# A change to a kernel

A Trainium2 kernel in raw Bass for eight cores. Each change is traced through the code before it is run; then its result is given, and at the end why.

## The inputs

From the reference program:

~~~python
kernel_name = 'mk_seq_postln_d1_jaxref_1024_4a6212'
def setup_inputs(seed: int = 0):
    np.random.seed(seed)
    _w = jnp.asarray
    def _L0_attn_setup():
        import jax, jax.numpy as jnp
        import numpy as np
        import math
        D_MODEL = 1024
        EMB = 1024
        key = jax.random.key(seed)
        ks = jax.random.split(key, 9)
        s = 1.0 / math.sqrt(EMB)
        x = jax.random.normal(ks[0], (4, 2048, EMB), dtype=jnp.float32)
        W1 = jax.random.uniform(ks[1], (EMB, EMB), minval=-s, maxval=s)
        b1 = jax.random.uniform(ks[2], (EMB,), minval=-s, maxval=s)
        W2 = jax.random.uniform(ks[3], (EMB, EMB), minval=-s, maxval=s)
        b2 = jax.random.uniform(ks[4], (EMB,), minval=-s, maxval=s)
        W3 = jax.random.uniform(ks[5], (EMB, EMB), minval=-s, maxval=s)
        b3 = jax.random.uniform(ks[6], (EMB,), minval=-s, maxval=s)
        W4 = jax.random.uniform(ks[7], (EMB, EMB), minval=-s, maxval=s)
        b4 = jax.random.uniform(ks[8], (EMB,), minval=-s, maxval=s)
        return {'x': x, 'W1': W1, 'b1': b1, 'W2': W2, 'b2': b2, 'W3': W3, 'b3': b3, 'W4': W4, 'b4': b4}
    _L0_attn_in = _L0_attn_setup()
    def _L0_ffn_setup():
        import jax, jax.numpy as jnp
        import numpy as np
        EPS = 1e-08
        key = jax.random.key(seed)
        kx, kw = jax.random.split(key)
        x = jax.random.normal(kx, (8, 4096, 1024), dtype=jnp.float32)
        weight = jax.random.normal(kw, (1024, 1024), dtype=jnp.float32) * (1.0 / np.sqrt(1024))
        return {'x': x, 'weight': weight}
    _L0_ffn_in = _L0_ffn_setup()
    _d = {
        "L0_attn_x": _L0_attn_in["x"],
        "L0_attn_W1": _L0_attn_in["W1"],
        "L0_attn_b1": _L0_attn_in["b1"],
        "L0_attn_W2": _L0_attn_in["W2"],
        "L0_attn_b2": _L0_attn_in["b2"],
        "L0_attn_W3": _L0_attn_in["W3"],
        "L0_attn_b3": _L0_attn_in["b3"],
        "L0_attn_W4": _L0_attn_in["W4"],
        "L0_attn_b4": _L0_attn_in["b4"],
        "L0_ffn_weight": _L0_ffn_in["weight"],
    }
    _x0 = _d["L0_attn_x"]
    _d["L0_attn_x"] = jax.random.normal(jax.random.fold_in(jax.random.key(seed), 1), (16, 4096, 1024), dtype=_x0.dtype)
    del _x0
    return _d
~~~

## The kernel

This version passes the check below. Parts that the changes do not touch are left out, as marked.

~~~python
import numpy as np
import ml_dtypes
from contextlib import ExitStack
import concourse.bass as bass
import concourse.mybir as mybir
from concourse.bass_utils import run_bass_kernel_spmd
from concourse.alu_op_type import AluOpType
F32 = mybir.dt.float32
BF16 = mybir.dt.bfloat16
FP8 = mybir.dt.float8e4
AX = mybir.AxisListType.X
AF = mybir.ActivationFunctionType
ADD, SUB, MUL = AluOpType.add, AluOpType.subtract, AluOpType.mult
MAXO, MINO = AluOpType.max, AluOpType.min
C1 = float(3 << 22)
NEG_BIG = -3.0e38
INV32 = 0.03125
INV127 = float(np.float32(1.0) / np.float32(127.0))
INVN = float(np.float32(1.0) / np.float32(1048576.0))
EPS_LN = 1e-5
EPS_Q = 1e-8
# ... lines 22 to 28 stand in the diff
    def ext(name, shape, dt=F32):
        return nc.dram_tensor(name, shape, dt, kind="ExternalInput").ap()
    def scratch(name, shape, dt):
        return nc.dram_tensor(name, shape, dt, kind="Internal").ap()
    xt = ext("xt", [B * S, D])
    xf = ext("xf", [B * D, S])
    w1t, w2t, w3t, w4 = (ext("w1t", [D, D]), ext("w2t", [D, D]),
                         ext("w3t", [D, D]), ext("w4", [D, D]))
    wt = ext("wt", [D, D])
    b1h, b2h, b3h = ext("b1h", [128, 8]), ext("b2h", [128, 8]), ext("b3h", [128, 8])
    b4h = ext("b4h", [128, D])
    out = nc.dram_tensor("out", [B * S, D], F32, kind="ExternalOutput").ap()
    qts = scratch("qts", [B * 8 * 128, S], BF16)
    abh = scratch("abh", [128, 8 * D], BF16)
    wvh = scratch("wvh", [128, 8 * D], BF16)
    ctx = ExitStack()
    with ctx:
        def sem(name):
            return ctx.enter_context(nc.semaphore(name))
        def sems(name, n):
            return [sem("%s%d" % (name, i)) for i in range(n)]
        def sb(name, shape, dt=F32, c=ctx):
            return c.enter_context(nc.sbuf_tensor(name, shape, dt))
        const_ld, b4_ld = sem("const_ld"), sem("b4_ld")
        w12_ld, w2b_ld = sems("w12_ld", 4), sems("w2b_ld", 4)
        w3_ld, w4_ld = sem("w3_ld"), sem("w4_ld")
        x_ld = sems("x_ld", 8)
        wt_ld = sems("wt_ld", 2)
        a_st, wv_st = sem("a_st"), sem("wv_st")
        a_ld, wv_ld = sem("a_ld"), sem("wv_ld")
        q_st = sems("q_st", 8)
        qt_ld, res_ld = sems("qt_ld", 2), sems("res_ld", 2)
        pt_ld, aqt_ld = sems("pt_ld", 4), sem("aqt_ld")
        o_st = sems("o_st", 2)
        fold_mm, foldv_mm = sem("fold_mm"), sem("foldv_mm")
        bias_mm, wmean_mm = sem("bias_mm"), sem("wmean_mm")
        p_mm, s_mm, pv_mm, ffn_mm = sem("p_mm"), sem("s_mm"), sem("pv_mm"), sem("ffn_mm")
        v_step = sem("v_step")
        vecs_dv, c_dv, bo_dv = sem("vecs_dv"), sem("c_dv"), sem("bo_dv")
        fodd_ev = sem("fodd_ev")
        wrow_dv, wq_dv = sem("wrow_dv"), sem("wq_dv")
        v_ev, s_ev, negm_dv = sem("v_ev"), sem("s_ev"), sem("negm_dv")
        bn1_dv, nmr_dv, aq_dv = sem("bn1_dv"), sem("nmr_dv"), sem("aq_dv")
        o_ev, f_ev, bn2_dv, out_dv = (sem("o_ev"), sem("f_ev"), sem("bn2_dv"),
                                      sem("out_dv"))
# ... lines 74 to 79 stand in the diff
        fold_ev, foldv_ev, u_ac, wabs_ac = (sem("fold_ev"), sem("foldv_ev"),
                                            sem("u_ac"), sem("wabs_ac"))
# ... lines 82 to 96 stand in the diff
        dotb = sb("dotb", [128, 1])
        epsln = sb("epsln", [128, 1])
        wscv, rws = sb("wscv", [128, 1]), sb("rws", [128, 1])
# ... lines 100 to 107 stand in the diff
            AS = sb("AS", [128, 12, TBW], BF16, c1)
            Wv = sb("Wv", [128, 8, D], BF16, c1)
            bob = sb("bob", [128, D], F32, c1)
        with ExitStack() as c2:
            scor = sb("scor", [128, S], F32, c2)
            Pb = sb("Pb", [128, S], BF16, c2)
            PT = sb("PT", [128, NST, 128], BF16, c2)
            attn = sb("attn", [128, D], F32, c2)
            x1b = [sb("x1_%d" % i, [128, D], F32, c2) for i in range(2)]
        ps = ctx.enter_context(nc.psum_tensor("ps", [128, 8, TBW], F32))
        QTr = [VP[:, 4 * r:4 * r + 4, :].rearrange("p a (z t) -> p (a z) t", z=2)
               for r in range(4)]
        XS = [[Wv[:, 2 * i:2 * i + 2, :].rearrange("p a (z t) -> p (a z) t", z=2)
               for i in range(4)],
              [VP[:, 16 + 2 * i:18 + 2 * i, :].rearrange("p a (z t) -> p (a z) t", z=2)
               for i in range(4)]]
        S1, S2, S4, S3 = (AS[:, 0:4, :], AS[:, 4:8, :], AS[:, 8:12, :], A[:, 0:4, TBW:D])
        p1b = [r2b[0][:, 0:TBW], r2b[0][:, TBW:D]]
# ... lines 126 to 131 stand in the diff
        b2rep = aqT
        b3rep = aqb[:].rearrange("p (c m) -> p c m", c=8)
        def tensor(e):
            for p in range(4):
                e.wait_ge(w12_ld[p], 32)
                for eb in range(8):
                    for c in (2 * p, 2 * p + 1):
                        mm = e.matmul(ps[:, eb, :], w1s[:, c, eb * 128:(eb + 1) * 128],
                                      w2s[:, c, 0:TBW], start=(c == 0), stop=(c == 7),
                                      skip_group_check=True)
                    if p == 3:
                        mm.then_inc(fold_mm, 1)
            for p in range(4):
                e.wait_ge(w2b_ld[p], 16)
                for eb in range(8):
# ... lines 147 to 150 left out
                    for c in (2 * p, 2 * p + 1):
                        mm = e.matmul(ps[:, eb, :], w1s[:, c, eb * 128:(eb + 1) * 128],
                                      w2s[:, c, TBW:D], start=(c == 0), stop=(c == 7),
                                      skip_group_check=True)
# ... lines 155 to 192 left out
            def proj_q7(b, g):
# ... lines 194 to 201 left out
                def product(bank, left, right, start, stop):
                    for c in range(4):
                        mm = e.matmul(ps[:, bank, :], left(c), right(c),
                                      start=(start and c == 0), stop=(stop and c == 3),
                                      skip_group_check=True)
                    mm.then_inc(w_mm, 1)
# ... lines 208 to 240 left out
                e.wait_ge(t_dv, 5 * P + 4)
                for i in range(2):
                    if g > 0:
                        e.wait_ge(w_dv, 10 * (G - 1) + 9 + i)
                    elif i == 0:
                        e.wait_ge(q_ev, NQP * (b + 1) - 1)
                    product(BKC[i], lambda c: S1[:, c, mc[i]], lambda c: T1[:, c, :],
                            True, False)
                e.wait_ge(t_dv, 5 * P + 5)
                for i in range(2):
                    e.wait_ge(w_dv, 10 * G + 3 + i)
                    product(BKB[i], lambda c: A[:, 4 + c, md[i]], lambda c: T4[:, c, :],
                            False, True)
                for i in range(2):
                    e.wait_ge(w_dv, 10 * G + 5 + i)
                    product(BKC[i], lambda c: S4[:, c, mc[i]],
                            lambda c: xT[:, 4 + c, c1], False, True)
# ... lines 258 to 265 stand in the diff
                            e.wait_ge(w_dv, 10 * NWG * (b + 1) - 3)
                        elif j == 2:
                            e.wait_ge(w_dv, 10 * NWG * (b + 1) - 1)
                        elif j == 3:
                            e.wait_ge(w_dv, 10 * NWG * (b + 1) - 2)
                        else:
                            e.wait_ge(v_ev, n - 3)
                        t0 = k * TBW + t4 * 128
                        for c in range(8):
                            mm = e.matmul(ps[:, n % 4, :], xT[:, c, t0:t0 + 128],
# ... lines 276 to 287 stand in the diff
                    mm = e.matmul(ps[:, j % 4, :], qtt[:, i % 2, c, :],
                                  xT[:, c, j * TBW:(j + 1) * TBW],
                                  start=(c == 0), stop=(c == 7))
                mm.then_inc(s_mm, 1)
            def ffn(F):
                e.wait_ge(aqt_ld, 16 * (F + 1))
                if F == 0:
                    e.wait_ge(wq_dv, 8)
                else:
                    e.wait_ge(f_ev, F)
                for h in range(2):
                    for c in range(8):
                        mm = e.matmul(ps[:, 6 + h, :], aqT[:, c, :],
                                      wqT[:, c, h * TBW:(h + 1) * TBW],
                                      start=(c == 0), stop=(c == 7))
                    mm.then_inc(ffn_mm, 1)
            def attend(E_):
                if E_ > 0:
                    e.wait_ge(o_ev, E_ * 2)
                for h in range(2):
                    for q in range(4):
                        if h == 0:
                            e.wait_ge(pt_ld[q], 16 * (E_ + 1))
                        for c in range(q * 8, q * 8 + 8):
                            mm = e.matmul(ps[:, 4 + h, :], PT[:, c, :],
# ... lines 313 to 340 left out
            for b in range(B):
# ... lines 342 to 346 left out
                if b == 0:
                    e.wait_ge(w3_ld, 16)
                    e.wait_ge(w4_ld, 16)
                    for n in range(16):
                        if n == 0:
                            e.wait_ge(w_ac, 4 * NWG)
                        elif n == 1:
                            e.wait_ge(w_dv, 10 * NWG)
                        elif n >= 4:
                            e.wait_ge(foldv_ev, n - 3)
                        eb, h = n // 2, n % 2
                        for c in range(8):
                            mm = e.matmul(ps[:, 4 + n % 4, :],
                                          w3s[:, c, eb * 128:(eb + 1) * 128],
                                          w4s[:, c, h * TBW:(h + 1) * TBW],
                                          start=(c == 0), stop=(c == 7))
                        mm.then_inc(foldv_mm, 1)
                    for h in range(2):
                        e.wait_ge(foldv_ev, 13 + h)
                        for c in range(8):
                            mm = e.matmul(ps[:, 4 + h, :], b3rep[:, c, :],
                                          w4s[:, c, h * TBW:(h + 1) * TBW],
                                          start=(c == 0), stop=(c == 7))
                        mm.then_inc(bias_mm, 1)
# ... lines 371 to 382 stand in the diff
                        scores(b, it, j)
                    if it >= 3:
                        ffn(T0 + it - 3)
# ... lines 386 to 389 left out
                if b + 1 == B:
# ... lines 391 to 401 left out
        def vector(e):
            steps = [0]
            def step(ins):
                steps[0] += 1
                ins.then_inc(v_step, 1)
# ... lines 407 to 473 left out
            def q_out7(b, g):
# ... lines 475 to 513 left out
                e.wait_ge(q_st[u1], 16 * (K1 // 4))
                for i in range(2):
                    e.wait_ge(w_mm, 14 * G + 13 + i)
                    e.wait_ge(w_dv, 10 * G + 1 + i)
                    e.scalar_tensor_tensor(out=QTr[(k0 + 1) % 4][:, ms[i], :],
                                           in0=ps[:, BKC[i], :],
                                           scalar=cb[:, ms[i]:ms[i] + 1], op0=ADD,
                                           in1=r6b[i], op1=ADD).then_inc(w_dv, 1)
            def q_out(k):
                for fb in range(8):
# ... lines 524 to 528 left out
                        a_sums(0, fb // 2 - 1)
                    if k == 1 and fb >= 4:
                        x_sums(0, 0, fb - 4)
                    e.wait_ge(p_mm, n + 1)
# ... lines 533 to 560 stand in the diff
                return stats[:, n:n + w]
            def scores_out(T, jp):
                if jp == 0 and T > 0:
                    e.wait_ge(exp_ac, T)
                e.wait_ge(s_mm, T * 8 + jp * 2 + 2)
                e.tensor_scalar(
                    out=scor[:, jp * 1024:(jp + 1) * 1024],
                    in0=ps[:, (jp * 2) % 4:(jp * 2) % 4 + 2, :],
                    scalar1=1.0, scalar2=NEG_BIG, op0=MUL, op1=MAXO,
                    accum_out=col(64 * (T % 2) + jp)).then_inc(s_ev, 1)
# ... lines 571 to 580 stand in the diff
                s2 = 64 * (Q % 2)
                e.wait_ge(v_step, bn1_at[Q])
                e.bn_aggr(out=col(s2 + 24, 2), in_=col(s2 + 12, 12)).then_inc(bn1_dv, 1)
                e.wait_ge(rstd1_ac, Q + 1)
                step(e.tensor_reduce(out=col(s2 + 58), in_=col(s2 + 54, 2),
                                     axis=AX, op=MAXO))
                step(e.tensor_reduce(out=col(s2 + 59), in_=col(s2 + 56, 2),
                                     axis=AX, op=MINO))
                e.wait_ge(v_step, steps[0])
                step(e.tensor_scalar(out=col(s2 + 60, 2), in0=col(s2 + 58, 2),
                                     scalar1=col(s2 + 24), scalar2=None, op0=SUB))
                e.wait_ge(v_step, steps[0])
                step(e.tensor_reduce(out=col(s2 + 62), in_=col(s2 + 60, 2),
                                     axis=AX, op=MAXO, apply_absolute_value=True))
                e.wait_ge(v_step, steps[0])
# ... lines 596 to 598 left out
                e.wait_ge(v_step, steps[0])
# ... lines 600 to 653 left out
            def norm2(F):
# ... lines 655 to 658 left out
                e.wait_ge(v_step, steps[0])
                e.bn_aggr(out=col(s3 + 48, 2), in_=col(s3 + 36, 12)).then_inc(bn2_dv, 1)
                e.wait_ge(rstd2_ac, F + 1)
                step(e.scalar_tensor_tensor(out=col(s3 + 53), in0=col(s3 + 48),
                                            scalar=-1.0, op0=MUL,
                                            in1=col(s3 + 52), op1=MUL))
                e.wait_ge(v_step, steps[0])
                e.tensor_scalar(out=x1f[:], in0=x1f[:], scalar1=col(s3 + 52),
                                scalar2=col(s3 + 53), op0=MUL,
                                op1=ADD).then_inc(out_dv, 1)
            def attn_out(E_, after_q):
                s1 = 64 * (E_ % 2)
# ... lines 671 to 676 stand in the diff
                    hs = slice(h * TBW, (h + 1) * TBW)
                    e.wait_ge(pv_mm, E_ * 8 + h * 4 + 4)
                    e.scalar_tensor_tensor(out=attn[:, hs], in0=ps[:, 4 + h, :],
                                           scalar=col(s1 + 11), op0=MUL,
                                           in1=r2b[E_ % 2][:, hs],
                                           op1=ADD).then_inc(o_ev, 1)
                    e.wait_ge(o_ev, E_ * 2 + h + 1)
                    step(e.tensor_reduce(out=col(s1 + 54 + h), in_=attn[:, hs],
                                         axis=AX, op=MAXO))
                    step(e.tensor_reduce(out=col(s1 + 56 + h), in_=attn[:, hs],
                                         axis=AX, op=MINO))
                    step(e.bn_stats(out=col(s1 + 12 + 6 * h, 6), in_=attn[:, hs]))
                bn1_at[E_] = steps[0]
            def last_quant():
                Q = B * NST - 1
                s2 = 64 * (Q % 2)
                e.wait_ge(v_step, nmq_at[Q])
# ... lines 694 to 749 left out
            for b in range(B):
# ... lines 751 to 757 left out
                if b > 0:
                    for which in range(4):
                        x_sums(b, 0, which)
                a_sums(b, 3)
                for g in range(NWG):
                    q_out7(b, g)
                if b == 0:
                    e.wait_ge(b4_ld, 16)
                    for h in range(2):
                        e.wait_ge(bias_mm, 4 + h)
                        hs = slice(h * TBW, (h + 1) * TBW)
# ... lines 769 to 790 stand in the diff
                    scores_out(T, 0)
                    scores_out(T, 1)
                    row_term(T)
# ... lines 794 to 829 left out
        def scalar(e):
            steps = [0]
            def step(ins):
                steps[0] += 1
                ins.then_inc(a_step, 1)
            for n in range(0, 16, 2):
                e.wait_ge(fold_mm, n + 1)
                h, eb = n // 8, n % 8
                e.activation(out=A[:, eb, h * TBW:(h + 1) * TBW], in_=ps[:, eb, :],
                             func=AF.Identity, bias=0.0, scale=1.0).then_inc(fold_ev, 1)
            for h in range(2):
                e.wait_ge(bias_mm, 2 + h)
                e.activation(out=ub[:, h * TBW:(h + 1) * TBW], in_=ps[:, 5 + h, :],
                             func=AF.Identity, bias=0.0, scale=1.0).then_inc(u_ac, 1)
            def q_out7(b, g):
                G, k0 = b * NWG + g, 2 + 2 * (g // 2)
                K0 = b * NTB + k0
                for i in range(2):
                    e.wait_ge(w_mm, 14 * G + 1 + i)
                    if G > 0:
                        e.wait_ge(w_dv, 10 * (G - 1) + 7 + i)
                    e.activation(out=p1b[i], in_=ps[:, BKA[i], :], func=AF.Identity,
                                 bias=0.0, scale=1.0).then_inc(w_ac, 1)
                e.wait_ge(q_st[(k0 % 4) * 2], 16 * (K0 // 4))
                for i in range(2):
                    m = 2 * (g % 2) + i
                    e.wait_ge(w_mm, 14 * G + 5 + i)
# ... lines 857 to 876 stand in the diff
                s2 = 64 * (Q % 2)
                e.wait_ge(bn1_dv, Q + 1)
                step(e.activation(out=col(s2 + 27), in_=col(s2 + 25), func=AF.Ln,
                                  bias=epsln[:], scale=1.0))
                e.wait_ge(a_step, steps[0])
                e.activation(out=col(s2 + 28), in_=col(s2 + 27), func=AF.Exp,
                             bias=0.0, scale=-0.5).then_inc(rstd1_ac, 1)
# ... lines 884 to 887 left out
                e.activation(out=x1b[Q % 2][:], in_=attn[:], func=AF.Identity,
                             scale=col(s2 + 28), bias=col(s2 + 29)).then_inc(x1_ac, 1)
            def expo(T):
                s0 = 64 * (T % 2)
# ... lines 892 to 895 left out
                e.activation(out=Pb[:], in_=scor[:], func=AF.Exp, scale=INV32,
                             bias=col(s0 + 9), accum_out=col(s0 + 10)).then_inc(exp_ac, 1)
# ... lines 898 to 914 left out
            def last_tiles():
# ... lines 916 to 926 left out
                e.activation(out=x1L, in_=attn[:], func=AF.Identity,
                             scale=col(s2 + 28), bias=col(s2 + 29)).then_inc(x1_ac, 1)
                norm2(L - 2)
                norm2(L - 1)
                for F in (L - 2, L - 1):
# ... lines 932 to 934 left out
                    e.activation(out=x1f[:], in_=x1f[:], func=AF.Identity,
                                 scale=col(s3 + 52),
                                 bias=col(s3 + 53)).then_inc(o62_ac, 1)
                e.wait_ge(bn2_dv, L + 1)
                step(e.activation(out=col(s2 + 14), in_=col(s2 + 13), func=AF.Ln,
                                  bias=epsln[:], scale=1.0))
                e.wait_ge(a_step, steps[0])
                e.activation(out=col(s2 + 15), in_=col(s2 + 14), func=AF.Exp,
                             bias=0.0, scale=-0.5).then_inc(rstd2_ac, 1)
                e.wait_ge(rstd2_ac, L + 1)
                e.wait_ge(out_dv, L + 1)
                e.activation(out=x1L[:, TBW:D], in_=x1L[:, TBW:D], func=AF.Identity,
                             scale=col(s2 + 15), bias=col(s2 + 16)).then_inc(o62_ac, 1)
                e.wait_ge(o62_ac, 3)
# ... lines 949 to 954 stand in the diff
                        norm1(T0 + it - 2)
                    expo(T0 + it)
                    if it >= 3:
                        norm2(T0 + it - 3)
                norm1(T0 + 30)
                if b + 1 == B:
                    last_tiles()
                    break
                if b + 1 < B:
                    for q in range(4):
                        e.wait_ge(pt_ld[q], 16 * (T0 + NST))
# ... lines 966 to 980 left out
        def gpsimd(e):
# ... lines 982 to 987 left out
            for p in range(4):
                lo, hi = 2 * p, 2 * p + 2
                e.dma_start(out=w1s[:, lo:hi, :],
                            in_=rows(w1t, lo, hi)).then_inc(w12_ld[p], 16)
                e.dma_start(out=w2s[:, lo:hi, 0:TBW],
                            in_=rows(w2t, lo, hi)[:, :, 0:TBW]).then_inc(w12_ld[p], 16)
            for p in range(4):
                lo, hi = 2 * p, 2 * p + 2
                e.dma_start(out=w2s[:, lo:hi, TBW:D],
                            in_=rows(w2t, lo, hi)[:, :, TBW:D]).then_inc(w2b_ld[p], 16)
            for k in range(NTB):
# ... lines 999 to 1004 stand in the diff
                for i in range(NST):
                    T = b * NST + i
                    if T >= 2:
                        e.wait_ge(s_mm, (T - 1) * 8)
                    e.dma_start(out=qtt[:, i % 2],
                                in_=qts[b * 1024:(b + 1) * 1024,
# ... lines 1011 to 1025 stand in the diff
                        elif k == 4:
                            e.wait_ge(aqt_ld, 16 * (b + 1) * NST)
                        elif k == 6:
                            e.wait_ge(w_mm, 14 * (b + 1) * NWG + 4)
# ... lines 1030 to 1032 left out
        def sync(e):
# ... lines 1034 to 1037 left out
            e.dma_start(out=abh, in_=A[:].rearrange("p c o -> p (c o)")).then_inc(a_st, 16)
            e.dma_start(out=bob[:], in_=b4h).then_inc(b4_ld, 16)
            def q_store(b, k):
                for h in range(2):
                    e.wait_ge(q_ev, b * NQP + k * 8 + h * 4 + 4)
                    e.dma_start(out=qts[b * 1024 + h * 512:b * 1024 + (h + 1) * 512,
# ... lines 1044 to 1046 left out
                                ).then_inc(q_st[(k % 4) * 2 + h], 16)
            def q_half(b, k, h):
                e.dma_start(out=qts[b * 1024 + h * 512:b * 1024 + (h + 1) * 512,
# ... lines 1050 to 1052 left out
                            ).then_inc(q_st[(k % 4) * 2 + h], 16)
            def q_store7(b, pi):
                G, k0 = b * NWG + 2 * pi + 1, 2 + 2 * pi
                e.wait_ge(w_ac, 4 * G + 4)
                q_half(b, k0, 0)
                e.wait_ge(w_dv, 10 * G + 6)
                q_half(b, k0 + 1, 1)
                e.wait_ge(w_dv, 10 * G + 8)
# ... lines 1061 to 1066 stand in the diff
                    e.wait_ge(ffn_mm, Q * 2)
                e.dma_start_transpose(out=aqT[:], in_=aqb[:]).then_inc(aqt_ld, 16)
            def out_store(F):
# ... lines 1070 to 1096 left out
                e.dma_start(out=out[L * 128:(L + 1) * 128, 0:TBW],
                            in_=x1L[:, 0:TBW]).then_inc(o_st[L % 2], 16)
            for b in range(B):
# ... lines 1100 to 1124 stand in the diff
                for it in range(NST):
                    if it >= 2:
                        aq_turn(T0 + it - 2)
                    if it >= 3:
                        out_store(T0 + it - 3)
                    p_turn(T0 + it)
                if b + 1 == B:
# ... lines 1132 to 1140 left out
                if b + 1 < B:
                    q_store(b + 1, 1)
                    e.wait_ge(pv_mm, (T0 + NST) * 8)
                    e.wait_ge(aq_dv, T0 + NST)
# ... lines 1145 to 1198 left out
    return np.concatenate(outs, axis=0)
~~~

## The check

Each version is built for the chip and then run in the instruction-level simulator with its race detector on. The run must end, and the outputs must be finite and agree with the reference within bounds. A version can fail by a data race, a semaphore race, a deadlock, NaN or inf, wrong values, a read of memory that it has not written, or a refusal by the build. The simulator fills memory that was never written with NaN and refuses most reads of bytes that still belong to an earlier tile.

## Change 1, to the kernel above

~~~diff
--- before.py
+++ after.py
@@ -22,7 +22,7 @@
 B, S, D = 2, 4096, 1024
 NTB, TBW = 8, 512
 NST = 32
-NPG = 80
+NPG = 32
 NQP, NWG = 16, 6
 def build_nc():
     nc = bass.Bass("TRN2", target_bir_lowering=False)
@@ -74,6 +74,9 @@
         q_ev = sem("q_ev")
         w_mm, w_ac, w_dv = sem("w_mm"), sem("w_ac"), sem("w_dv")
         as_dv, t_dv = sem("as_dv"), sem("t_dv")
+        y_mm, y_ac, y_dv = sem("y_mm"), sem("y_ac"), sem("y_dv")
+        ws_dv, xs_dv = sem("ws_dv"), sem("xs_dv")
+        rt_dv, res_po = sem("rt_dv"), sem("res_po")
         aqh_dv, aqh_ld = sem("aqh_dv"), sems("aqh_ld", 2)
         o62_ac, last_st = sem("o62_ac"), sem("last_st")
         a_step = sem("a_step")
@@ -82,15 +85,19 @@
         rstd1_ac, x1_ac, exp_ac, rstd2_ac = (sem("rstd1_ac"), sem("x1_ac"),
                                              sem("exp_ac"), sem("rstd2_ac"))
         xT = sb("xT", [128, 8, S], BF16)
+        with ExitStack() as cw:
+            wsa = sb("wsa", [128, 2, D], F32, cw)
         wqT = sb("wqT", [128, 8, D], FP8)
         ub = sb("ub", [128, D])
         with ExitStack() as cq:
             r67b = sb("r67b", [128, D], F32, cq)
         qtt = sb("qtt", [128, 2, 8, 128], BF16)
         r2b = [sb("r2b%d" % i, [128, D]) for i in range(2)]
+        with ExitStack() as cv:
+            r67v = sb("r67v", [128, D], F32, cv)
         aqb = sb("aqb", [128, D], BF16)
+        junk = sb("junk", [128, D], BF16)
         aqT = sb("aqT", [128, 8, 128], BF16)
-        junk = sb("junk", [128, D], BF16)
         b1f, b2f, b3f = sb("b1f", [128, 8]), sb("b2f", [128, 8]), sb("b3f", [128, 8])
         b1b = sb("b1b", [128, 8], BF16)
         cb = sb("cb", [128, 8])
@@ -100,8 +107,11 @@
         onesf = sb("onesf", [128, 128])
         stats = sb("stats", [128, 128])
         with ExitStack() as c0:
-            w1s, w2s, w3s, w4s = (sb("w%ds" % i, [128, 8, D], BF16, c0)
-                                  for i in range(1, 5))
+            w1s, w2s, w3s = (sb("w%ds" % i, [128, 8, D], BF16, c0)
+                             for i in range(1, 4))
+            with ExitStack() as c00:
+                w4s = sb("w4s", [128, 8, D], BF16, c00)
+            wst = sb("wst", [128, 2, D], F32, c0)
         VP = sb("VP", [128, NST, D], BF16)
         with ExitStack() as c1:
             A = sb("A", [128, 8, D], BF16, c1)
@@ -126,6 +136,11 @@
         r6b = [r2b[1][:, 0:TBW], r2b[1][:, TBW:D]]
         r67 = [r67b[:, 0:TBW], r67b[:, TBW:D]]
         BKA, BKB, BKC = (0, 4), (1, 3), (2, 5)
+        VS1, VS2, VS3, VS4 = [A[:, 2 * i:2 * i + 2, :].rearrange(
+            "p a (z t) -> p (a z) t", z=2) for i in range(4)]
+        VT1, VT2, VT4, VT3 = (AS[:, 0:4, :], AS[:, 4:8, :], AS[:, 8:12, :],
+                              Wv[:, 0:4, TBW:D])
+        r67y = [r67v[:, 0:TBW], r67v[:, TBW:D]]
         aqT62, aqT63 = (Pb[:, 1024:2048].rearrange("p (c m) -> p c m", c=8),
                         Pb[:, 0:1024].rearrange("p (c m) -> p c m", c=8))
         x1L, qL = scor[:, 0:D], scor[:, D:2 * D]
@@ -258,8 +273,8 @@
             def proj_v(b, k):
                 for t4 in range(4):
                     for h in range(2):
-                        n = b * 64 + k * 8 + t4 * 2 + h
-                        j = n - b * 64
+                        j = k * 8 + t4 * 2 + h
+                        n = b * 16 + j
                         if j == 0:
                             e.wait_ge(w_ac, 4 * NWG * (b + 1))
                         elif j == 1:
@@ -276,12 +291,73 @@
                                           Wv[:, c, h * TBW:(h + 1) * TBW],
                                           start=(c == 0), stop=(c == 7))
                         mm.then_inc(p_mm, 1)
+            def proj_v7(b, g):
+                G, P, k0 = b * NWG + g, b * 3 + g // 2, 2 + 2 * (g // 2)
+                t4s = (2 * (g % 2), 2 * (g % 2) + 1)
+                m0 = [slice(k0 * TBW + t * 128, k0 * TBW + t * 128 + 128) for t in t4s]
+                m1 = [slice((k0 + 1) * TBW + t * 128, (k0 + 1) * TBW + t * 128 + 128)
+                      for t in t4s]
+                ms = [slice(t * 128, t * 128 + 128) for t in t4s]
+                def product(bank, left, right, start, stop):
+                    for c in range(4):
+                        mm = e.matmul(ps[:, bank, :], left(c), right(c),
+                                      start=(start and c == 0), stop=(stop and c == 3),
+                                      skip_group_check=True)
+                    mm.then_inc(y_mm, 1)
+                for i in range(2):
+                    if g > 0:
+                        e.wait_ge(y_ac, 4 * (G - 1) + 3 + i)
+                    elif i == 0:
+                        e.wait_ge(v_ev, 16 * (b + 1) - 3)
+                    elif b == 0:
+                        e.wait_ge(bo_dv, 2)
+                    else:
+                        e.wait_ge(w_dv, 10 * NWG * (b + 1))
+                    product(BKA[i], lambda c: xT[:, c, m0[i]], lambda c: Wv[:, c, 0:TBW],
+                            True, False)
+                e.wait_ge(ws_dv, 4 * b + 2)
+                e.wait_ge(xs_dv, 5 * P + 2)
+                for i in range(2):
+                    if g > 0:
+                        e.wait_ge(y_dv, 10 * (G - 1) + 7 + i)
+                    else:
+                        e.wait_ge(v_ev, 16 * (b + 1) - 2 + 2 * i)
+                    product(BKB[i], lambda c: VS2[:, c, ms[i]], lambda c: VT2[:, c, :],
+                            True, False)
+                for i in range(2):
+                    e.wait_ge(y_ac, 4 * G + 1 + i)
+                    product(BKA[i], lambda c: xT[:, 4 + c, m0[i]],
+                            lambda c: Wv[:, 4 + c, 0:TBW], False, True)
+                e.wait_ge(ws_dv, 4 * b + 4)
+                e.wait_ge(xs_dv, 5 * P + 3)
+                for i in range(2):
+                    e.wait_ge(y_dv, 10 * G + 1 + i)
+                    product(BKB[i], lambda c: VS3[:, c, ms[i]], lambda c: VT3[:, c, :],
+                            False, False)
+                e.wait_ge(xs_dv, 5 * P + 4)
+                for i in range(2):
+                    if g > 0:
+                        e.wait_ge(y_dv, 10 * (G - 1) + 9 + i)
+                    elif i == 0:
+                        e.wait_ge(v_ev, 16 * (b + 1) - 1)
+                    product(BKC[i], lambda c: VS1[:, c, ms[i]], lambda c: VT1[:, c, :],
+                            True, False)
+                for i in range(2):
+                    e.wait_ge(y_dv, 10 * G + 3 + i)
+                    product(BKB[i], lambda c: xT[:, 4 + c, m1[i]],
+                            lambda c: VT4[:, c, :], False, True)
+                e.wait_ge(xs_dv, 5 * P + 5)
+                for i in range(2):
+                    e.wait_ge(y_dv, 10 * G + 5 + i)
+                    product(BKC[i], lambda c: VS4[:, c, ms[i]],
+                            lambda c: Wv[:, 4 + c, TBW:D], False, True)
             def scores(b, i, j):
                 T = b * NST + i
                 if j == 0:
                     e.wait_ge(qt_ld[i % 2], 16 * (T // 2 + 1))
                 if i == 0 and j == 0:
-                    e.wait_ge(v_ev, (b + 1) * 64)
+                    e.wait_ge(y_ac, 4 * NWG * (b + 1))
+                    e.wait_ge(y_dv, 10 * NWG * (b + 1))
                 elif i > 0 or j >= 4:
                     e.wait_ge(s_ev, (T * 8 + j - 4) // 2 + 1)
                 for c in range(8):
@@ -371,12 +447,14 @@
                     e.wait_ge(foldv_ev, 16)
                 else:
                     e.wait_ge(wv_ld, 16)
-                for k in range(NTB):
+                for k in range(2):
                     proj_v(b, k)
-                    if b == 0 and k == 2:
+                    if b == 0 and k == 0:
                         e.wait_ge(wrow_dv, 1)
                         e.matmul(ps[:, 6, 0:1], onesf[:], stats[:, 104:105],
                                  start=True, stop=True).then_inc(wmean_mm, 1)
+                for g in range(NWG):
+                    proj_v7(b, g)
                 T0 = b * NST
                 for it in range(NST):
                     for j in range(4):
@@ -533,28 +611,100 @@
                     e.tensor_scalar(out=QTr[k % 4][:, fb, :], in0=ps[:, n % 4, :],
                                     scalar1=cb[:, fb:fb + 1], scalar2=None,
                                     op0=ADD).then_inc(q_ev, 1)
-            def v_out(b, k):
-                if k < 4:
-                    e.wait_ge(q_st[2 * k], 32 * (b + 1))
-                    e.wait_ge(q_st[2 * k + 1], 32 * (b + 1))
-                for t4 in range(4):
-                    for h in range(2):
-                        n = k * 8 + t4 * 2 + h
-                        e.wait_ge(p_mm, b * NPG + NQP + n + 1)
-                        e.tensor_tensor(out=VP[:, k * 4 + t4, h * TBW:(h + 1) * TBW],
-                                        in0=ps[:, n % 4, :],
-                                        in1=bob[:, h * TBW:(h + 1) * TBW],
-                                        op=ADD).then_inc(v_ev, 1)
+            def w_sums(b, which):
+                W11, W12 = Wv[:, 0:4, 0:TBW], Wv[:, 0:4, TBW:D]
+                W21, W22 = Wv[:, 4:8, 0:TBW], Wv[:, 4:8, TBW:D]
+                if which == 0:
+                    if b == 0:
+                        e.wait_ge(foldv_ev, 16)
+                    else:
+                        e.wait_ge(wv_ld, 16)
+                    e.tensor_tensor(out=VT1, in0=W12, in1=W11, op=SUB).then_inc(ws_dv, 1)
+                    e.wait_ge(ws_dv, 4 * b + 1)
+                    e.tensor_tensor(out=VT2, in0=W22, in1=VT1, op=SUB).then_inc(ws_dv, 1)
+                    e.wait_ge(ws_dv, 4 * b + 2)
+                    e.tensor_tensor(out=VT4, in0=W21, in1=VT2, op=SUB).then_inc(ws_dv, 1)
+                else:
+                    e.wait_ge(p_mm, (b + 1) * NPG)
+                    e.wait_ge(wv_st, 16)
+                    e.tensor_tensor(out=VT3, in0=W22, in1=W12, op=SUB).then_inc(ws_dv, 1)
+            def v_sums(b, pi, which):
+                P, k0 = b * 3 + pi, 2 + 2 * pi
+                a0, a1 = (slice(k0 * TBW, (k0 + 1) * TBW),
+                          slice((k0 + 1) * TBW, (k0 + 2) * TBW))
+                X11, X12 = xT[:, 0:4, a0], xT[:, 4:8, a0]
+                X21, X22 = xT[:, 0:4, a1], xT[:, 4:8, a1]
+                last = 14 * (b * NWG + 2 * pi - 1)
+                if which == 0:
+                    if pi > 0:
+                        e.wait_ge(y_mm, last + 4)
+                    e.tensor_tensor(out=VS2, in0=X21, in1=X22, op=ADD).then_inc(xs_dv, 1)
+                    e.wait_ge(xs_dv, 5 * P + 1)
+                    e.tensor_tensor(out=VS2, in0=VS2, in1=X11, op=SUB).then_inc(xs_dv, 1)
+                elif which == 1:
+                    if pi > 0:
+                        e.wait_ge(y_mm, last + 8)
+                    e.tensor_tensor(out=VS3, in0=X11, in1=X21, op=SUB).then_inc(xs_dv, 1)
+                elif which == 2:
+                    if pi > 0:
+                        e.wait_ge(y_mm, last + 10)
+                    e.tensor_tensor(out=VS1, in0=X21, in1=X22, op=ADD).then_inc(xs_dv, 1)
+                else:
+                    if pi > 0:
+                        e.wait_ge(y_mm, last + 14)
+                    e.wait_ge(xs_dv, 5 * P + 2)
+                    e.tensor_tensor(out=VS4, in0=X12, in1=VS2, op=SUB).then_inc(xs_dv, 1)
+            def v_out7(b, g):
+                G, k0 = b * NWG + g, 2 + 2 * (g // 2)
+                more = g % 2 == 1 and g < NWG - 1
+                r0 = [k0 * 4 + 2 * (g % 2), k0 * 4 + 2 * (g % 2) + 1]
+                r1 = [r0[0] + 4, r0[1] + 4]
+                for i in range(2):
+                    e.wait_ge(y_mm, 14 * G + 3 + i)
+                    e.wait_ge(y_ac, 4 * G + 1 + i)
+                    if g > 0:
+                        e.wait_ge(y_dv, 10 * (G - 1) + 9 + i)
+                    e.tensor_tensor(out=r6b[i], in0=ps[:, BKB[i], :], in1=p1b[i],
+                                    op=ADD).then_inc(y_dv, 1)
+                if more:
+                    v_sums(b, g // 2 + 1, 0)
+                for i in range(2):
+                    e.wait_ge(y_mm, 14 * G + 7 + i)
+                    e.tensor_tensor(out=r67y[i], in0=ps[:, BKB[i], :], in1=p1b[i],
+                                    op=ADD).then_inc(y_dv, 1)
+                if more:
+                    v_sums(b, g // 2 + 1, 1)
+                if g == 0:
+                    for r in range(4, 8):
+                        e.wait_ge(q_st[r], 32 * (b + 1))
+                for i in range(2):
+                    e.wait_ge(y_mm, 14 * G + 9 + i)
+                    e.wait_ge(y_dv, 10 * G + 3 + i)
+                    e.tensor_tensor(out=VP[:, r1[i], TBW:D], in0=ps[:, BKC[i], :],
+                                    in1=r67y[i], op=ADD).then_inc(y_dv, 1)
+                if more:
+                    v_sums(b, g // 2 + 1, 2)
+                for i in range(2):
+                    e.wait_ge(y_mm, 14 * G + 11 + i)
+                    e.tensor_tensor(out=VP[:, r1[i], 0:TBW], in0=ps[:, BKB[i], :],
+                                    in1=p1b[i], op=ADD).then_inc(y_dv, 1)
+                for i in range(2):
+                    e.wait_ge(y_mm, 14 * G + 13 + i)
+                    e.wait_ge(y_dv, 10 * G + 1 + i)
+                    e.tensor_tensor(out=VP[:, r0[i], TBW:D], in0=ps[:, BKC[i], :],
+                                    in1=r6b[i], op=ADD).then_inc(y_dv, 1)
+                if more:
+                    v_sums(b, g // 2 + 1, 3)
             def w_quant(c):
-                w = r2b[c % 2]
+                w = wst[:, c % 2, :]
                 e.wait_ge(wt_ld[c % 2], 16 * (4 + c // 2 + 1))
-                step(e.tensor_scalar(out=w[:], in0=w[:], scalar1=rws[:], scalar2=1.0,
+                step(e.tensor_scalar(out=w, in0=w, scalar1=rws[:], scalar2=1.0,
                                      op0=MUL, op1=MINO))
                 e.wait_ge(v_step, steps[0])
-                step(e.tensor_scalar(out=w[:], in0=w[:], scalar1=-1.0, scalar2=C1,
+                step(e.tensor_scalar(out=w, in0=w, scalar1=-1.0, scalar2=C1,
                                      op0=MAXO, op1=ADD))
                 e.wait_ge(v_step, steps[0])
-                e.tensor_scalar(out=wqT[:, c, :], in0=w[:], scalar1=-C1, scalar2=None,
+                e.tensor_scalar(out=wqT[:, c, :], in0=w, scalar1=-C1, scalar2=None,
                                 op0=ADD, saturate=False).then_inc(wq_dv, 1)
             bn1_at, nmq_at = {}, {}
             def col(n, w=1):
@@ -571,10 +721,10 @@
             def row_term(T):
                 s0 = 64 * (T % 2)
                 e.wait_ge(res_ld[T % 2], 16 * (T // 2 + 1))
-                step(e.scalar_tensor_tensor(
+                e.scalar_tensor_tensor(
                     out=junk[:], in0=r2b[T % 2][:], scalar=1.0, op0=MUL,
-                    in1=ub[:], op1=MUL, accum_out=col(s0 + 5)))
-                e.wait_ge(v_step, steps[0])
+                    in1=ub[:], op1=MUL, accum_out=col(s0 + 5)).then_inc(rt_dv, 1)
+                e.wait_ge(rt_dv, T + 1)
                 step(e.tensor_scalar(out=col(s0 + 4), in0=col(s0 + 5),
                                      scalar1=dotb[:], scalar2=None, op0=ADD))
             def norm1(Q):
@@ -671,6 +821,7 @@
                 e.wait_ge(exp_ac, E_ + 1)
                 step(e.reciprocal(out=col(s1 + 11), in_=col(s1 + 10)))
                 e.wait_ge(v_step, steps[0])
+                e.wait_ge(res_po, E_ + 1)
                 if after_q:
                     e.wait_ge(aq_dv, E_)
                 for h in range(2):
@@ -769,22 +920,29 @@
                         e.tensor_tensor(out=bob[:, hs], in0=ps[:, 4 + h, :],
                                         in1=bob[:, hs], op=ADD).then_inc(bo_dv, 1)
                     e.wait_ge(bo_dv, 2)
-                for k in range(NTB):
-                    v_out(b, k)
-                    if b == 0 and k == 1:
-                        e.wait_ge(wabs_ac, 8)
-                        e.tensor_reduce(out=stats[:, 104:105], in_=stats[:, 96:104],
-                                        axis=AX, op=ADD).then_inc(wrow_dv, 1)
-                    if b == 0 and k == 2:
-                        e.wait_ge(wmean_mm, 1)
-                        step(e.tensor_scalar(out=wscv[:], in0=ps[:, 6, 0:1], scalar1=INVN,
-                                             scalar2=EPS_Q, op0=MUL, op1=ADD))
-                        e.wait_ge(v_step, steps[0])
-                        step(e.reciprocal(out=rws[:], in_=wscv[:]))
-                        e.wait_ge(v_step, steps[0])
-                    if b == 0 and 3 <= k < 7:
-                        w_quant(2 * (k - 3))
-                        w_quant(2 * (k - 3) + 1)
+                w_sums(b, 0)
+                for which in range(4):
+                    v_sums(b, 0, which)
+                if b == 0:
+                    e.wait_ge(wabs_ac, 8)
+                    e.tensor_reduce(out=stats[:, 104:105], in_=stats[:, 96:104],
+                                    axis=AX, op=ADD).then_inc(wrow_dv, 1)
+                    e.wait_ge(wmean_mm, 1)
+                    step(e.tensor_scalar(out=wscv[:], in0=ps[:, 6, 0:1], scalar1=INVN,
+                                         scalar2=EPS_Q, op0=MUL, op1=ADD))
+                    e.wait_ge(v_step, steps[0])
+                    step(e.reciprocal(out=rws[:], in_=wscv[:]))
+                    e.wait_ge(v_step, steps[0])
+                    for c in range(5):
+                        w_quant(c)
+                w_sums(b, 1)
+                for g in range(NWG):
+                    v_out7(b, g)
+                    if b == 0 and g == 0:
+                        w_quant(5)
+                        w_quant(6)
+                    if b == 0 and g == 2:
+                        w_quant(7)
                 T0 = b * NST
                 for it in range(NST):
                     T = T0 + it
@@ -857,20 +1015,53 @@
                     e.activation(out=QTr[k0 % 4][:, m, :], in_=ps[:, BKA[i], :],
                                  func=AF.Identity, bias=cb[:, m:m + 1],
                                  scale=1.0).then_inc(w_ac, 1)
+            def w_abs(c):
+                e.wait_ge(wt_ld[c % 2], 16 * (c // 2 + 1))
+                if c > 0:
+                    e.wait_ge(wabs_ac, c)
+                e.activation(out=junk[:], in_=wsa[:, c % 2, :], func=AF.Abs, bias=0.0,
+                             scale=1.0,
+                             accum_out=stats[:, 96 + c:97 + c]).then_inc(wabs_ac, 1)
+            def v_out(b, k):
+                e.wait_ge(q_st[2 * k], 32 * (b + 1))
+                e.wait_ge(q_st[2 * k + 1], 32 * (b + 1))
+                for t4 in range(4):
+                    for h in range(2):
+                        n = k * 8 + t4 * 2 + h
+                        e.wait_ge(p_mm, b * NPG + NQP + n + 1)
+                        e.activation(out=VP[:, k * 4 + t4, h * TBW:(h + 1) * TBW],
+                                     in_=ps[:, n % 4, :], func=AF.Identity, bias=0.0,
+                                     scale=1.0).then_inc(v_ev, 1)
+            def v_out7(b, g):
+                G, k0 = b * NWG + g, 2 + 2 * (g // 2)
+                for i in range(2):
+                    e.wait_ge(y_mm, 14 * G + 1 + i)
+                    if G > 0:
+                        e.wait_ge(y_dv, 10 * (G - 1) + 7 + i)
+                    e.activation(out=p1b[i], in_=ps[:, BKA[i], :], func=AF.Identity,
+                                 bias=0.0, scale=1.0).then_inc(y_ac, 1)
+                if g == 0:
+                    e.wait_ge(q_st[4], 32 * (b + 1))
+                    e.wait_ge(q_st[5], 32 * (b + 1))
+                if b == 0 and g == 4:
+                    e.wait_ge(wq_dv, 8)
+                for i in range(2):
+                    e.wait_ge(y_mm, 14 * G + 5 + i)
+                    e.activation(out=VP[:, k0 * 4 + 2 * (g % 2) + i, 0:TBW],
+                                 in_=ps[:, BKA[i], :], func=AF.Identity, bias=0.0,
+                                 scale=1.0).then_inc(y_ac, 1)
             for g in range(NWG):
                 q_out7(0, g)
+                if g % 2 == 1:
+                    w_abs(g - 1)
+                    w_abs(g)
             for n in range(16):
                 e.wait_ge(foldv_mm, n + 1)
                 eb, h = n // 2, n % 2
                 e.activation(out=Wv[:, eb, h * TBW:(h + 1) * TBW], in_=ps[:, 4 + n % 4, :],
                              func=AF.Identity, bias=0.0, scale=1.0).then_inc(foldv_ev, 1)
-            for c in range(8):
-                e.wait_ge(wt_ld[c % 2], 16 * (c // 2 + 1))
-                if c > 0:
-                    e.wait_ge(wabs_ac, c)
-                e.activation(out=junk[:], in_=r2b[c % 2][:], func=AF.Abs, bias=0.0,
-                             scale=1.0,
-                             accum_out=stats[:, 96 + c:97 + c]).then_inc(wabs_ac, 1)
+            w_abs(6)
+            w_abs(7)
             def col(n):
                 return stats[:, n:n + 1]
             def norm1(Q):
@@ -949,6 +1140,10 @@
                 e.dma_start(out=out[L * 128:(L + 1) * 128, TBW:D],
                             in_=x1L[:, TBW:D]).then_inc(last_st, 16)
             for b in range(B):
+                for k in range(2):
+                    v_out(b, k)
+                for g in range(NWG):
+                    v_out7(b, g)
                 T0 = b * NST
                 for it in range(NST):
                     if it >= 2:
@@ -999,6 +1194,12 @@
                 x_load(0, k)
             e.dma_start(out=w3s[:], in_=rows(w3t, 0, 8)).then_inc(w3_ld, 16)
             e.dma_start(out=w4s[:], in_=rows(w4, 0, 8)).then_inc(w4_ld, 16)
+            def res_add(T):
+                e.wait_ge(res_ld[T % 2], 16 * (T // 2 + 1))
+                e.wait_ge(rt_dv, T + 1)
+                e.wait_ge(bo_dv, 2)
+                e.tensor_tensor(out=r2b[T % 2][:], in0=r2b[T % 2][:], in1=bob[:],
+                                op=ADD).then_inc(res_po, 1)
             for b in range(B):
                 for r in range(8):
                     e.wait_ge(q_st[r], 32 * (b + 1))
@@ -1011,15 +1212,21 @@
                                         i * 128:(i + 1) * 128].rearrange(
                                             "(c p) t -> p c t", p=128)
                                 ).then_inc(qt_ld[i % 2], 16)
-                    if T == 0:
-                        e.wait_ge(wq_dv, 8)
+                    if i == 0:
+                        e.wait_ge(y_dv, 10 * NWG * (b + 1))
+                    else:
+                        res_add(T - 1)
                     if T >= 2:
                         e.wait_ge(o_ev, (T - 1) * 2)
                     e.dma_start(out=r2b[i % 2][:],
                                 in_=xt[T * 128:(T + 1) * 128, :]
                                 ).then_inc(res_ld[i % 2], 16)
+                if b + 1 == B:
+                    res_add(B * NST - 1)
                 if b + 1 < B:
                     for k in range(NTB):
+                        if k == 2:
+                            res_add((b + 1) * NST - 1)
                         e.wait_ge(s_mm, ((b + 1) * NST - 1) * 8 + k + 1)
                         if k == 2:
                             e.wait_ge(aqt_ld, 16 * ((b + 1) * NST - 1))
@@ -1061,6 +1268,11 @@
                 q_half(b, k0, 1)
                 e.wait_ge(w_dv, 10 * G + 10)
                 q_half(b, k0 + 1, 0)
+            def w_load1(c):
+                if c >= 2:
+                    e.wait_ge(wabs_ac, c - 1)
+                e.dma_start(out=wsa[:, c % 2, :], in_=wt[c * 128:(c + 1) * 128, :]
+                            ).then_inc(wt_ld[c % 2], 16)
             def aq_turn(Q):
                 e.wait_ge(aq_dv, Q + 1)
                 if Q > 0:
@@ -1100,25 +1312,22 @@
                 if b == 0:
                     q_store(0, 0)
                     q_store(0, 1)
+                    w_load1(0)
+                    w_load1(1)
                 for pi in range(3):
                     q_store7(b, pi)
+                    if b == 0:
+                        w_load1(2 * pi + 2)
+                        w_load1(2 * pi + 3)
                 if b == 0:
-                    for c in range(8):
-                        if c >= 2:
-                            e.wait_ge(wabs_ac, c - 1)
-                        e.dma_start(out=r2b[c % 2][:],
-                                    in_=wt[c * 128:(c + 1) * 128, :]
-                                    ).then_inc(wt_ld[c % 2], 16)
                     e.wait_ge(foldv_ev, 16)
                     e.dma_start(out=wvh,
                                 in_=Wv[:].rearrange("p c o -> p (c o)")).then_inc(wv_st, 16)
+                    e.wait_ge(bias_mm, 5)
                     for c in range(8):
                         if c >= 2:
                             e.wait_ge(wq_dv, c - 1)
-                        else:
-                            e.wait_ge(wabs_ac, 7 + c)
-                        e.dma_start(out=r2b[c % 2][:],
-                                    in_=wt[c * 128:(c + 1) * 128, :]
+                        e.dma_start(out=wst[:, c % 2, :], in_=wt[c * 128:(c + 1) * 128, :]
                                     ).then_inc(wt_ld[c % 2], 16)
                     e.wait_ge(wv_st, 16)
                 T0 = b * NST
~~~

### Trace

1. Hunks in order.
- `NPG` goes from 80 to 32.
- New semaphores `y_*`, `ws_dv`, `xs_dv`, `rt_dv`, `res_po`.
- SBUF: `wsa` (8 KiB) lies under `wqT`, `r67v` (4 KiB) under `aqb` and `junk`, and `wst` (8 KiB) takes the start of the freed `w4s`.
- Views: `VS*` on `A`, `VT*` on `AS` and `Wv`.
- TensorE: `proj_v` only for k<2, then `proj_v7` on banks 0–5; the `scores` wait changes.
- VectorE: `w_sums`, `v_sums`, `v_out7`; `w_quant` uses `wst`; `row_term` increments `rt_dv`; `attn_out` waits `res_po`.
- ScalarE: `w_abs`, `v_out`, `v_out7`. GpSimd: `res_add`. Sync: `w_load1`, and second-round loads into `wst`.

2. Counts. Per batch `p_mm` gets 16 from Q and 2·8 from V, which is `NPG = 32`. In `proj_v`, n = 16b+j. At j=4 of batch 0 the wait is `v_ev` 1, which frees bank 0; at j=15 it is 12, which frees bank 3. These agree.

3. Algebra of `proj_v7`. VT4 is W21−VT2, the negative of the usual T4, so it is added. BKA gives X11·W11 + X12·W21. BKB gathers S2T2, then S3T3, then X22·VT4; BKC gathers S1T1, then S4·W22. `r6b` = P1+P6 and `r67y` = P1+P6+P7. The four outputs are the Winograd blocks, and rows `r0`, `r1` match `m0`, `m1`. W12 is never read after `VT3` replaces it. No fault here.

4. PSUM for g=0. Bank 0 was last used by j=12: `v_ev` 16(b+1)−3. Banks 1 and 3 wait −2 and 0, bank 2 waits −1. Banks 4 and 5 wait `bo_dv` 2 in batch 0 and `w_dv` 120 in batch 1. For g>0 the waits `y_ac` 4(G−1)+3+i, `y_dv` 10(G−1)+7+i and +9+i name the last readers of A, B and C. For g=5, G=5: 23, 47 and 49. Closed.

5. Sums. Per pair `xs_dv` rises by 2,1,1,1, and the product waits are 2,3,4,5. For pi=1, `last`=14 and VS2 waits `y_mm` 18, the second P6 of G=1; VS3 22, VS1 24 and VS4 28 likewise name the last reads. `VT3` waits `p_mm` (b+1)·32 and `wv_st` 16, so both the direct products and the store of `Wv` have finished. Does the write of `A` by `VS*` meet the `abh` store? S3 is already `A[:, 0:4, TBW:D]`, written by the same engine in the Q phase, so the ordering with that store is needed earlier; its line is among those left out.

6. Overlays. `bob` sits at 44–48 KiB of its region (A 16, AS 12, Wv 16), past the 44 KiB of `scor` to `x1b`, so `res_add` reads intact bytes in both batches. `wqT` over `wsa`: VectorE waits `wabs_ac` 8 before the first `w_quant`. `r67v` over `aqb`/`junk`: `bo_dv` follows `bias_mm` 5, and `wabs_ac` 8 precedes `v_out7`. In batch 1, GpSimd waits `aqt_ld` 16·32 before loading chunk 4, and the Q products need that chunk, so `aqb` is free.

7. `wst` over VP. At 48–56 KiB it covers VP rows 24–27. Row 24 is first written by ScalarE at g=4, behind `wq_dv` 8. Against `w4s`: the loads wait `bias_mm` 5, the last product that reads `w4s`. The data is safe.

8. `res_add`. At T, GpSimd waits `rt_dv` T, adds into the buffer of T−1, then waits `o_ev` (T−1)·2, that is `attn_out(T−2)`, whose `res_po` T−1 came one trip before. No cycle is seen. For T=31 of batch 0 the add stands at k=2, before that trip's `s_mm` wait. Adding `bob` to the residual instead of V holds because the softmax weights are normalised by `col(s1 + 11)`, and `row_term` reads the raw residual first.

9. `wt_ld`. First round: `w_load1(c)` increments `wt_ld[c % 2]` by 16, and `w_abs(c)` waits `16 * (c // 2 + 1)`. For c=6 the wait is 64, the fourth load on `wt_ld[0]`. Second round: the `wst` load c=0 also increments `wt_ld[0]`, the fifth. The diff removes
`else: e.wait_ge(wabs_ac, 7 + c)`,
which held that load until `w_abs(6)` had finished. Are the fourth and fifth loads still kept apart?

10. Sync's order now: `w_load1(6)` (after `wabs_ac` 5), `w_load1(7)` (after 6), `foldv_ev` 16, the `wvh` store, `bias_mm` 5, then `wst` c=0 and c=1 at once, since only `c >= 2` waits. ScalarE's order: `w_abs(4)`, `w_abs(5)`, sixteen fold copies, `w_abs(6)`. So `foldv_ev` 16 comes before `w_abs(6)` and says nothing of the arrival of `w_load1(6)`. `bias_mm` 5 comes from TensorE behind `foldv_ev` 14; it too does not wait for `wt_ld`. No wait on `wt_ld` or on `wabs_ac` 7 stands between the two issues.

11. Could the shared queue order the completions? The Trainium skill's DMA page says completion is not FIFO per issuing engine. It also warns that where two DMAs in flight share a semaphore, a wait meant for the first can be met by early increments of the second. Here `wt_ld[0]` stands at 48, `w_load1(6)` and `wst` c=0 each owe 16, and ScalarE waits for 64. The wait can pass on a mixture, and `w_abs(6)` would then read `wsa[:, 0, :]` before all of it has landed. c=7 and c=1 repeat this on `wt_ld[1]`. From c=2 on, `wq_dv` c−1 proves the preceding load of that parity has landed.

12. The rest of the second round: `w_quant(0)` waits 16·5 = 80, which needs both loads complete, so that wait is sound. The exposed waits are those of `w_abs(6)` and `w_abs(7)`. Numerically, the fold copies leave the fourth load ample time, so values would probably come out right; the fault is one of ordering that a race detector sees.

13. Forecast. Arithmetic, banks, overlays and waits elsewhere close on the printed lines, with some ordering in lines left out. What remains is the removed `wabs_ac` wait: moving to `wst` removed the buffer hazard it guarded, but it was also what separated the two rounds on `wt_ld`. The wait for 64 can be met by different increments, a semaphore race, expected before any data fault. The doubt is whether the detector treats transfers of one queue as ordered.

Verdict before the run: it fails with a semaphore race (chance of passing: 27 in 100).

### Result

The version failed with a semaphore race.

~~~text
SemaphoreRace: SP (I-21219) increments semaphore 120:wt_ld0 from 64 to 80 and is not ordered after Activation (I-19121)'s wait for it >= 64, which can be met by SP (I-21213) (incremented it to 64) and also by this update: on hardware the wait may pass after either.
~~~

## Trying a fix

Steps 9 to 11 found this fault: the message's wait for 64 on `wt_ld0` is `w_abs(6)`, I-21213 is `w_load1(6)`, and I-21219 is the `wst` load of c=0. The repair orders c=0 and c=1 behind `wabs_ac` 7 and 8.

~~~diff
--- before.py
+++ after.py
@@ -1328,4 +1328,6 @@
                         if c >= 2:
                             e.wait_ge(wq_dv, c - 1)
+                        else:
+                            e.wait_ge(wabs_ac, 7 + c)
                         e.dma_start(out=wst[:, c % 2, :], in_=wt[c * 128:(c + 1) * 128, :]
                                     ).then_inc(wt_ld[c % 2], 16)
~~~

`wabs_ac` reaches 7 and 8 only after `w_abs(6)` and `w_abs(7)` have passed their waits for 64, so the fifth increments become ordered after those waits. From c=2 on, `wq_dv` does the same. No cycle appears: both `w_load1` transfers are issued earlier on Sync, and ScalarE needs no `wst` load before `w_abs(7)`. No space or count changes. The remaining risk is a second fault hidden by this one, perhaps in an overlay whose ordering rests on left-out lines. Chance of passing: 82 in 100.

The patched version passed the check.

The pass confirms that ordering the second-round loads of c=0 and c=1 behind `wabs_ac` 7 and 8 ends the semaphore race, and that it hid no second fault that the check sees; the patched version was not run on a chip. The patch cures the fault. It gives up the overlap of the c=0 load with `w_abs(6)` and of the c=1 load with `w_abs(6)` and `w_abs(7)`, and keeps the separate buffers. No other hunk was tested alone.

## Why change 1 failed

An increment that a `>=` wait did not count is safe when it is ordered after that wait or after the increments that the wait counted; here the `wst` load of c=0 had neither order. The message reports that either load can meet the wait, and the Trainium skill's DMA page warns of this for two DMAs in flight on one semaphore. Before the change, the removed wait on `wabs_ac` supplied the first order. A chip is exposed to the same early pass; harm here needs a late load, and was not run.

The trace in hindsight. The forecast was right: steps 9 to 11 decided it. The result settles step 13's doubt: the detector does not take these two loads of one queue as ordered. Step 4 has a false number: it gives 23 for G=5, but `y_ac` 4(G−1)+3 is 4·4+3 = 19; its 47 and 49 are right, and the wait still names the last reader, so the closing stands. Step 5 left the `abh` store order to lines left out. Step 12's "would probably come out right" is a guess about timing, not run. The pass of the patched version supports, in the simulator, the closings of steps 2 to 8.

To carry over. When a second round of DMA loads moves to a new buffer and its buffer-reuse wait is dropped, check whether that wait also kept the two rounds apart on a shared semaphore.
